# A change to a kernel

A Trainium2 kernel in Tile for eight cores. Each change is traced through the code before it is run; then its result is given, and at the end why.

## The inputs

From the reference program:

~~~python
kernel_name = 'mk_decoder_preln_d1_seqx_r8_08f2de'
~~~

The reference program's inputs, by name, type and shape, before any split over the cores:

~~~text
x: bfloat16 [16, 128, 256]
ctx_2048: bfloat16 [16, 128, 256]
L0_attn_wq: bfloat16 [256, 256]
L0_attn_bq: bfloat16 [256]
L0_attn_wk: bfloat16 [256, 256]
L0_attn_bk: bfloat16 [256]
L0_attn_wv: bfloat16 [256, 256]
L0_attn_bv: bfloat16 [256]
L0_attn_wo: bfloat16 [256, 256]
L0_attn_bo: bfloat16 [256]
L0_xattn_Wq: bfloat16 [128, 128]
L0_xattn_bq: bfloat16 [128]
L0_xattn_Wk: bfloat16 [128, 128]
L0_xattn_bk: bfloat16 [128]
L0_xattn_Wv: bfloat16 [128, 128]
L0_xattn_bv: bfloat16 [128]
L0_xattn_Wo: bfloat16 [128, 128]
L0_xattn_bo: bfloat16 [128]
L0_ffn_Wr: bfloat16 [32, 256]
L0_ffn_br: bfloat16 [32]
L0_ffn_W1: bfloat16 [32, 128, 256]
L0_ffn_W2: bfloat16 [32, 256, 128]
L0_ffn_Ws1: bfloat16 [256, 256]
L0_ffn_Ws2: bfloat16 [256, 256]
~~~

## The kernel

This version passes the check below. Parts that the changes do not touch are left out, as marked.

~~~python
from contextlib import ExitStack
from concourse import mybir
from concourse.masks import make_identity
S3 = ("core_a", "core_b", "hbm")
DT = mybir.dt.bfloat16
F32 = mybir.dt.float32
I32 = mybir.dt.int32
ACT = mybir.ActivationFunctionType
OP = mybir.AluOpType
AX = mybir.AxisListType
ENG = mybir.EngineType
SELF_SCALE = 1.0 / 16.0
# ... lines 13 to 21 left out
def kernel(tc, ins, outs):
    nc = tc.nc
    out = outs[0]
    V, A, G, T, SY = nc.vector, nc.scalar, nc.gpsimd, nc.tensor, nc.sync
    with ExitStack() as st:
# ... lines 27 to 33 left out
        def wtile(name, shape, dt=DT, bufs=2):
            return wp.tile(shape, dt, name=name, tag=name, bufs=bufs)
        def bank(tag, name, dt=F32):
            n = 512 if dt == F32 else 1024
            if tag == "sc":
                return ps.tile([128, 2, n], dt, name=name, tag="sc", bufs=2)[:, 0, :]
            return ps.tile([128, n], dt, name=name, tag=tag, bufs=2 if tag == "mm" else 1)
        def pair(name):
            return ps.tile([128, 2, 512], F32, name=name, tag="sc", bufs=2)
        rows = lambda n: ins[n].rearrange("(a n) -> a n", a=1)
        cols = lambda n: ins[n].rearrange("(n a) -> n a", a=1)
        sq = lambda n: ins[n].rearrange("(c p) o -> p c o", p=128)
        xs = ctile("xs", [128, 2, 256])
        cx = ctile("cx", [128, 2, 256])
        wq, wk, wv, wo = [ctile(n, [128, 2, 256]) for n in ("wq", "wk", "wv", "wo")]
        bqk = ctile("bqk", [128, 2, 2])
        brow = ctile("brow", [128, 4, 256])
        w1s = ctile("w1s", [128, 4, 256])
        w2s = ctile("w2s", [128, 4, 2, 128])
        xw = ctile("xw", [128, 4, 128])
        xb = ctile("xb", [128, 3])
        wr = ctile("wr", [32, 256])
        s1 = ctile("s1", [128, 2, 256])
        s2 = ctile("s2", [128, 2, 256])
        warm = ctile("warm", [128, 512])
        A.preload_act_table_set("natural_log_exp_and_others")
        V.memset(warm[:], 0.0)
        V.memset(brow[:], 0.0)
        SY.dma_start(out=xs[:], in_=ins["x"].rearrange("b t d -> t b d"))
        A.dma_start(out=wq[:], in_=sq("L0_attn_wq"))
        SY.dma_start(out=wk[:], in_=sq("L0_attn_wk"))
# ... lines 65 to 78 stand in the diff
        pwarm = bank("y", "pwarm")
        for i in range(8):
            T.matmul(pwarm[:], warm[:, 0:128], warm[:], start=True, stop=True)
        ident = ctile("ident", [128, 128])
        make_identity(nc, ident[:])
        e0 = ctile("e0", [128, 128])
        G.memset(e0[:], 1.0)
        G.affine_select(out=e0[:], in_=e0[:], pattern=[[0, 128]], compare_op=OP.is_equal, fill=0.0, base=0, channel_multiplier=1)
        def blockmask(name, w, j):
            nb = 128 // w
            t = ctile(name + "t", [128, nb], F32)
            G.memset(t[:], 1.0)
            G.affine_select(out=t[:], in_=t[:], pattern=[[-w, nb]], compare_op=OP.is_ge, fill=0.0, base=0, channel_multiplier=1)
            G.affine_select(out=t[:], in_=t[:], pattern=[[w, nb]], compare_op=OP.is_ge, fill=0.0, base=w - 1, channel_multiplier=-1)
            r = ctile(name, [128, j], F32)
            V.tensor_reduce(out=r[:], in_=t[:].rearrange("p (i j) -> p j i", j=j), axis=AX.X, op=OP.add)
            return r
        m16 = blockmask("m16", 16, 2)
        m8 = blockmask("m8", 8, 4)
        va = [ctile(f"va{b}", [128, 16, 17]) for b in range(2)]
        G.memset(va[0][:], 1.0)
        G.dma_start(out=wo[:], in_=sq("L0_attn_wo"))
        G.dma_start(out=brow[0:1, 1, :], in_=rows("L0_attn_bo"))
        G.dma_start(out=xb[:, 0:1], in_=cols("L0_xattn_bk"))
        G.dma_start(out=brow[0:1, 2, 0:128], in_=rows("L0_xattn_bv"))
        G.dma_start(out=xb[:, 1:2], in_=cols("L0_xattn_bq"))
        G.dma_start(out=xb[:, 2:3], in_=cols("L0_xattn_bo"))
        G.dma_start(out=brow[0:1, 3, 0:32], in_=rows("L0_ffn_br"))
        G.memset(va[1][:], 1.0)
        kx = ctile("kx", [128, 2, 256])
        kxe = ctile("kxe", [128, 4, 2, 256])
        vx = ctile("vx", [128, 2, 2, 16, 9])
        G.memset(vx[:], 1.0)
        tie = ctile("tie", [128, 32], F32)
# ... lines 113 to 119 left out
        x1 = [ctile(f"x1_{b}", [128, 256], F32) for b in range(2)]
        x2 = [ctile(f"x2_{b}", [128, 256], F32) for b in range(2)]
        rall = ctile("rall", [128, 96], F32)
        def moments(src):
            s6 = wtile("s6", [128, 6], F32, 4)
            V.bn_stats(out=s6[:], in_=src)
            mv = wtile("mv", [128, 2], F32, 4)
            V.bn_aggr(out=mv[:], in_=s6[:])
            return mv
        def rstd(mv, eng):
            rs = wtile("rs", [128, 1], F32, 4)
            ve = wtile("ve", [128, 1], F32, 4)
            if eng is G:
                G.tensor_tensor(out=ve[:], in0=mv[:, 1:2], in1=eps[:], op=OP.add)
                G.tensor_tensor(out=rs[:], in0=ve[:], in1=mhalf[:], op=OP.pow)
            else:
                A.activation(ve[:], mv[:, 1:2], ACT.Ln, bias=eps[:])
                A.activation(rs[:], ve[:], ACT.Exp, scale=-0.5)
            return rs
        def centered(src, mv, name):
            xc = wtile(name, [128, 256])
            V.tensor_scalar(out=xc[:], in0=src, scalar1=mv[:, 0:1], scalar2=None, op0=OP.subtract)
            return xc
        def transpose2(xn, name, tag):
            p = bank(tag, "p_" + name, DT)
            for c in range(2):
                T.transpose(p[:, c * 128:(c + 1) * 128], xn[:, c * 128:(c + 1) * 128], ident[:])
            xT = wtile(name, [128, 2, 128])
            V.tensor_copy(xT[:].rearrange("p a b -> p (a b)"), p[:, 0:256])
            return xT
        def safe_probs(s, n, w, scale, pt):
            mx = wtile("fmx", [128, n], F32)
            V.tensor_reduce(out=mx[:], in_=s, axis=AX.X, op=OP.max)
            V.tensor_scalar(out=mx[:], in0=mx[:], scalar1=-scale, scalar2=None, op0=OP.mult)
            pn = wtile("fpn", [128, 512])
            for i in range(n):
                A.activation(pn[:, i * w:(i + 1) * w], s[:, i, :], ACT.Exp, bias=mx[:, i:i + 1], scale=scale)
            m = n * w // 128
            pp = bank("mm", "fpp", DT)
# ... lines 159 to 250 stand in the diff
                    o = (b * 2 + kc) * 128
# ... lines 252 to 271 stand in the diff
                for kc in range(2):
                    for i2 in range(2):
                        i = ip * 2 + i2
                        T.matmul(s[:, i2, kc * 256:(kc + 1) * 256], kxe[32 * i:32 * i + 32, j, self.b, kc * 128:(kc + 1) * 128], self.qx[32 * i:32 * i + 32, :], start=True, stop=True)
                pt = wtile("pt", [128, 2, 2, 2, 128], bufs=4)
                A.activation(pt[:].rearrange("p i k c q -> p (i k c q)"), s[:].rearrange("p i f -> p (i f)"), ACT.Exp, scale=CROSS_SCALE)
                self.pts[u] = pt
            def values(self, u):
                if self.po is None:
                    self.po = bank(self.tag, "pox")
                pov = self.po[:, 0:288].rearrange("p (c h e) -> p c h e", c=2, h=16)
                j, ip = divmod(u, 2)
                pt = self.pts.pop(u)
                for i2 in range(2):
                    h = (ip * 2 + i2) * 4 + j
                    for qc in range(2):
                        for kc in range(2):
                            T.matmul(pov[:, qc, h, :], pt[:, i2, kc, qc, :], vx[:, self.b, kc, h, :], start=kc == 0, stop=kc == 1)
            def safe(self):
                self.po = bank(self.tag, "pox")
                pov = self.po[:, 0:288].rearrange("p (c h e) -> p c h e", c=2, h=16)
                for j in range(4):
                    for i in range(4):
                        h = i * 4 + j
                        s = bank("mm", "fs")
                        for qc in range(2):
                            T.matmul(s[:, qc * 256:(qc + 1) * 256], self.qx[32 * i:32 * i + 32, qc * 128:(qc + 1) * 128], kxe[32 * i:32 * i + 32, j, self.b, :], start=True, stop=True)
                        pt = wtile("fpt", [128, 4, 128])
                        safe_probs(s[:].rearrange("p (c k) -> p c k", c=2), 2, 256, CROSS_SCALE, pt[:].rearrange("p a q -> p (a q)"))
                        for qc in range(2):
                            for kc in range(2):
                                T.matmul(pov[:, qc, h, :], pt[:, qc * 2 + kc, :], vx[:, self.b, kc, h, :], start=kc == 0, stop=kc == 1)
            def norm(self):
                po = self.po
                ri = rall[:, 32 + self.b * 32:64 + self.b * 32]
                V.reciprocal(ri.rearrange("p (c h) -> p c h", c=2), po[:, 0:288].rearrange("p (c h e) -> p c h e", c=2, h=16)[:, :, :, 8])
                self.on = wtile("onx", [128, 32, 8])
                V.tensor_tensor(out=self.on[:], in0=po[:, 0:288].rearrange("p (g e) -> p g e", e=9)[:, :, 0:8], in1=ri.unsqueeze(2).broadcast_to([128, 32, 8]), op=OP.mult)
            def turn(self):
                self.oT = transpose2(self.on[:].rearrange("p g e -> p (g e)"), "oTx", self.tag)
            def project(self):
                pw = bank(self.tag, "p_xo")
                T.matmul(pw[:, 0:256], xwT[:, 3, :], self.oT[:].rearrange("p c q -> p (c q)"), start=True, stop=True)
                V.scalar_tensor_tensor(out=x2[self.b][:], in0=pw[:, 0:256], scalar=xb[:, 2:3], in1=x1[self.b][:], op0=OP.add, op1=OP.add)
        w1o = ctile("w1o", [128, 1024])
        w2o = ctile("w2o", [128, 1024])
        w1a = ctile("w1a", [128, 8, 1024])
        w2a = ctile("w2a", [128, 8, 1024])
        wrT = ctile("wrT", [128, 2, 32])
# ... lines 321 to 352 stand in the diff
        class Moe:
            def __init__(self, b, tag, eng):
# ... lines 355 to 361 stand in the diff
                self.rs = rstd(self.mv, self.eng)
            def turn(self, tag):
                self.xT = transpose2(self.xc, "x3T", tag)
            def logits(self, tag):
                pl = bank(tag, "p_l")
                for c in range(2):
                    T.matmul(pl[:, 0:32], self.xT[:, c, :], wrT[:, c, :], start=c == 0, stop=c == 1)
                self.zz = wtile("zz", [128, 32], F32)
                V.scalar_tensor_tensor(out=self.zz[:], in0=pl[:, 0:32], scalar=self.rs[:], in1=brb[:], op0=OP.mult, op1=OP.add)
                self.ez = wtile("ez", [128, 32], F32)
                A.activation(self.ez[:], self.zz[:], ACT.Exp, scale=-1.0)
            def scores(self):
                ez = self.ez
                V.tensor_scalar(out=ez[:], in0=ez[:], scalar1=1.0, scalar2=None, op0=OP.add)
                self.sg = wtile("sg", [128, 32], F32)
                V.reciprocal(self.sg[:], ez[:])
            def groups(self):
                key = wtile("key", [128, 8, 4], F32)
                V.tensor_tensor(out=key[:].rearrange("p g f -> p (g f)"), in0=self.sg[:], in1=tie[:], op=OP.mult)
# ... lines 381 to 405 left out
            def inv_var(self):
                self.r2 = wtile("r2f", [128, 1], F32)
                V.tensor_scalar(out=self.r2[:], in0=self.mv[:, 1:2], scalar1=1e-5, scalar2=None, op0=OP.add)
                V.reciprocal(self.r2[:], self.r2[:])
                self.r2b = wtile("r2b", [128, 1])
                V.tensor_copy(self.r2b[:], self.r2[:])
            def gates(self):
                pgt = bank("mm", "p_gt", DT)
                T.transpose(pgt[:, 0:128], self.gq[:].rearrange("p r e -> p (r e)"), ident[:])
                self.gT = wtile("gT", [128, 128])
                V.tensor_copy(self.gT[:], pgt[:, 0:128])
            def shared(self):
                ph = bank("mm", "p_sh")
                for h in range(2):
                    for c in range(2):
                        T.matmul(ph[:, h * 128:(h + 1) * 128], s1T[:, h, c, :], self.xT[:, c, :], start=c == 0, stop=c == 1)
                T.matmul(ph[:, 256:384], self.r2b[:].broadcast_to([128, 128]), ident[:], start=True, stop=True)
                r = wtile("rsh", [128, 2, 128])
                V.tensor_scalar(out=r[:].rearrange("p h t -> p (h t)"), in0=ph[:, 0:256], scalar1=0.0, scalar2=None, op0=OP.max)
                rr = wtile("rsh2", [128, 2, 128])
                V.tensor_tensor(out=rr[:], in0=r[:], in1=ph[:, 256:384].unsqueeze(1).broadcast_to([128, 2, 128]), op=OP.mult)
                V.tensor_tensor(out=self.sqa[:, 32:34, :], in0=r[:], in1=rr[:], op=OP.mult)
            def hidden_mm(self, g, ph):
# ... lines 429 to 467 stand in the diff
                    T.matmul(self.py[:, 0:256], self.sqa[:, 32 + h, :], s2T[:, h, :], start=h == 0, stop=False)
            def out(self, g):
                for i in range(g, g + 2):
                    for e in range(4):
                        T.matmul(self.py[:, 0:256], self.a[i][:, e * 128:(e + 1) * 128], w2a[:, i, e * 256:(e + 1) * 256], start=False, stop=i == 7 and e == 3)
            def finish(self):
                nat = lambda t: t.rearrange("p (d c) -> p d c", c=2)
                V.tensor_tensor(out=nat(ys[self.b][:]), in0=self.py[:, 0:256].rearrange("p (c d) -> p d c", c=2), in1=nat(x2[self.b][:]), op=OP.add)
            def all(self):
                self.center()
                self.turn("mm")
                self.inv_var()
                self.logits("mm")
                self.scores()
# ... lines 482 to 494 stand in the diff
            with tc.collective(replica_groups=GROUPS, shared_outs=[ev[b][:]], sems=1) as cc:
                cc.remote_dma_broadcast_einops(ev[b][:], ys[b][:], remote_sem=cc.sems[0], repeat="R p f -> S p R f")
                cc.wait_inc(cc.sems[0], 16, acquire=[ev[b][:]])
            SY.dma_start(out=out.rearrange("(r b) t d -> b t r d", b=2)[b], in_=ev[b][:])
        fl = ctile("fl", [128, 1])
        fls = ctile("fls", [128, 4], F32)
        fle = ctile("fle", [128, 8, 4], F32)
        fli = ctile("fli", [128, 1], I32)
        def flag(tag):
            ok = wtile("ok", [128, 96], F32)
            ok2 = wtile("ok2", [128, 96], F32)
            cnt = wtile("cnt", [128, 1], F32)
            V.tensor_scalar(out=ok[:], in0=rall[:], scalar1=1e-30, scalar2=None, op0=OP.is_ge)
            V.scalar_tensor_tensor(out=ok2[:], in0=rall[:], scalar=1e30, in1=ok[:], op0=OP.is_le, op1=OP.mult, accum_out=cnt[:])
            V.tensor_scalar(out=fl[:], in0=cnt[:], scalar1=-1.0, scalar2=96.0, op0=OP.mult, op1=OP.add)
            p = bank(tag, "p_f")
            T.matmul(p[:, 0:1], ones[:], fl[:], start=True, stop=True)
            V.tensor_copy(fls[:], p[:, 0:1].broadcast_to([128, 4]))
            with tc.collective(replica_groups=GROUPS, shared_outs=[fle[:]], sems=1) as cc:
                cc.remote_dma_broadcast_einops(fle[:], fls[:], remote_sem=cc.sems[0], repeat="R p f -> S p R f")
                cc.wait_inc(cc.sems[0], 16, acquire=[fle[:]])
        def flag_total():
# ... lines 517 to 543 stand in the diff
            c0.values(7)
            c0.norm()
            c1.scores(2)
            c1.values(0)
            c0.turn()
            c1.scores(3)
            c1.values(1)
            c0.project()
            c1.scores(4)
            c1.values(2)
            m0.center()
            m0.inv_var()
            c1.scores(5)
            c1.values(3)
            m0.turn("mm")
            c1.scores(6)
# ... lines 560 to 644 stand in the diff
                c.project()
                Moe(b, "y", G).all()
                send(b)
~~~

## The check

Each version is built for the chip and then run in the instruction-level simulator with its race detector on. The run must end, and the outputs must be finite and agree with the reference within bounds. A version can fail by a data race, a semaphore race, a deadlock, NaN or inf, wrong values, a read of memory that it has not written, or a refusal by the build. The simulator fills memory that was never written with NaN and refuses most reads of bytes that still belong to an earlier tile. Tile gives a tile its slot at its first write; tiles of one tag take their slots in the order in which the code first writes them, while other ready work may be reordered; a deadlock over slots is found when the kernel is built. The race detector takes semaphore waits and drains, with what follows from them, as order. Queue order serves between TensorE's matmuls and transposes, except in the row-tile case below; on another engine it does not order a compute instruction's write after an earlier compute instruction's read, whatever the distance. It also counts as data races, when nothing orders them, two engines on one PSUM bank and 32-partition quadrant, reads included; two matmuls from different row tiles of one tiling mode into one bank and quadrant; and two Pool instructions in which different Q7 cores both read or both write the same 16 partitions, the cores being counted from each operand's start partition. A wait on an engine's compute instruction covers its earlier compute instructions. Most reads of SBUF or PSUM bytes last written under another tensor's name are refused, padding included.

## Change 1, to the kernel above

~~~diff
--- before.py
+++ after.py
@@ -65,14 +65,14 @@
         A.dma_start(out=wv[:], in_=sq("L0_attn_wv"))
         SY.dma_start(out=bqk[:, 0, :], in_=ins["L0_attn_bq"].rearrange("(c p) -> p c", p=128))
         SY.dma_start(out=bqk[:, 1, :], in_=ins["L0_attn_bk"].rearrange("(c p) -> p c", p=128))
-        A.dma_start(out=w1s[:], in_=ins["L0_ffn_W1"].rearrange("e m d -> m e d"))
-        A.dma_start(out=w2s[:], in_=ins["L0_ffn_W2"].rearrange("e (p c) m -> p e c m", p=128))
         SY.dma_start(out=brow[0:1, 0, :], in_=rows("L0_attn_bv"))
         for i, n in enumerate(("Wk", "Wv")):
             SY.dma_start(out=xw[:, i, :], in_=ins["L0_xattn_" + n][:, :])
         SY.dma_start(out=cx[:], in_=ins["ctx_2048"].rearrange("b f s -> f b s"))
+        SY.dma_start(out=w1s[:], in_=ins["L0_ffn_W1"].rearrange("e m d -> m e d"))
         for i, n in ((2, "Wq"), (3, "Wo")):
             SY.dma_start(out=xw[:, i, :], in_=ins["L0_xattn_" + n][:, :])
+        SY.dma_start(out=w2s[:], in_=ins["L0_ffn_W2"].rearrange("e (p c) m -> p e c m", p=128))
         SY.dma_start(out=wr[:], in_=ins["L0_ffn_Wr"][:, :])
         SY.dma_start(out=s1[:], in_=ins["L0_ffn_Ws1"].rearrange("(h p) d -> p h d", p=128))
         SY.dma_start(out=s2[:], in_=ins["L0_ffn_Ws2"].rearrange("(p c) o -> p c o", p=128))
@@ -159,92 +159,96 @@
             for i in range(m):
                 T.transpose(pp[:, i * 128:(i + 1) * 128], pn[:, i * 128:(i + 1) * 128], ident[:])
             V.tensor_copy(pt, pp[:, 0:m * 128])
-        def self_head(b, tag):
-            mv = moments(xs[:, b, :])
-            rs = rstd(mv, A)
-            xn = wtile("xn1", [128, 256])
-            V.tensor_scalar(out=xn[:], in0=xs[:, b, :], scalar1=mv[:, 0:1], scalar2=rs[:], op0=OP.subtract, op1=OP.mult)
-            xT = transpose2(xn, "x1T", tag)
-            pq = []
-            for n, w in (("p_q", wq), ("p_k", wk)):
-                p = bank("mm", n)
-                pq.append(p)
+        class Self:
+            def __init__(self, b, tag):
+                self.b, self.tag, self.pts, self.po = b, tag, {}, None
+            def moments(self):
+                self.mv = moments(xs[:, self.b, :])
+            def norm(self):
+                rs = rstd(self.mv, A)
+                self.xn = wtile("xn1", [128, 256])
+                V.tensor_scalar(out=self.xn[:], in0=xs[:, self.b, :], scalar1=self.mv[:, 0:1], scalar2=rs[:], op0=OP.subtract, op1=OP.mult)
+            def turn(self):
+                self.xT = transpose2(self.xn, "x1T", self.tag)
+            def qk(self):
+                pq = []
+                for n, w in (("p_q", wq), ("p_k", wk)):
+                    p = bank("mm", n)
+                    pq.append(p)
+                    for c in range(2):
+                        for d in range(2):
+                            T.matmul(p[:, c * 128:(c + 1) * 128], w[:, d, c * 128:(c + 1) * 128], self.xT[:, d, :], start=d == 0, stop=d == 1)
+                self.kT = wtile("kT", [128, 2, 128])
+                self.qb = wtile("qb", [128, 2, 2, 128])
                 for c in range(2):
-                    for d in range(2):
-                        T.matmul(p[:, c * 128:(c + 1) * 128], w[:, d, c * 128:(c + 1) * 128], xT[:, d, :], start=d == 0, stop=d == 1)
-            kT = wtile("kT", [128, 2, 128])
-            qb = wtile("qb", [128, 2, 2, 128])
-            for c in range(2):
-                V.scalar_tensor_tensor(out=qb[:, c], in0=pq[0][:, c * 128:(c + 1) * 128].unsqueeze(1).broadcast_to([128, 2, 128]), scalar=bqk[:, 0, c:c + 1], in1=m16[:].unsqueeze(2).broadcast_to([128, 2, 128]), op0=OP.add, op1=OP.mult)
-                if b == 0:
-                    A.activation(kT[:, c, :], pq[1][:, c * 128:(c + 1) * 128], ACT.Identity, bias=bqk[:, 1, c:c + 1])
-                else:
-                    V.tensor_scalar(out=kT[:, c, :], in0=pq[1][:, c * 128:(c + 1) * 128], scalar1=bqk[:, 1, c:c + 1], scalar2=None, op0=OP.add)
-            return qb, kT, xT
-        def self_v(b, tag, xT):
-            pv = bank(tag, "p_v")
-            for d in range(2):
-                T.matmul(pv[:, 0:256], xT[:, d, :], wv[:, d, :], start=d == 0, stop=False)
-            T.matmul(pv[:, 0:256], e0[:], brow[:, 0, :], start=False, stop=True)
-            V.tensor_copy(va[b][:, :, 0:16], pv[:, 0:256].rearrange("p (h e) -> p h e", h=16))
-        def self_units(b, tag, qb, kT, xT, safe=False):
-            if safe:
-                self_v(b, tag, xT)
-                po = bank(tag, "po")
+                    V.scalar_tensor_tensor(out=self.qb[:, c], in0=pq[0][:, c * 128:(c + 1) * 128].unsqueeze(1).broadcast_to([128, 2, 128]), scalar=bqk[:, 0, c:c + 1], in1=m16[:].unsqueeze(2).broadcast_to([128, 2, 128]), op0=OP.add, op1=OP.mult)
+                    if self.b == 0:
+                        A.activation(self.kT[:, c, :], pq[1][:, c * 128:(c + 1) * 128], ACT.Identity, bias=bqk[:, 1, c:c + 1])
+                    else:
+                        V.tensor_scalar(out=self.kT[:, c, :], in0=pq[1][:, c * 128:(c + 1) * 128], scalar1=bqk[:, 1, c:c + 1], scalar2=None, op0=OP.add)
+            def v(self):
+                pv = bank(self.tag, "p_v")
+                for d in range(2):
+                    T.matmul(pv[:, 0:256], self.xT[:, d, :], wv[:, d, :], start=d == 0, stop=False)
+                T.matmul(pv[:, 0:256], e0[:], brow[:, 0, :], start=False, stop=True)
+                V.tensor_copy(va[self.b][:, :, 0:16], pv[:, 0:256].rearrange("p (h e) -> p h e", h=16))
+            def scores(self, c):
+                s = pair("s")
+                for ip in range(2):
+                    for i2 in range(2):
+                        i = ip * 2 + i2
+                        T.matmul(s[:, i2, ip * 256:(ip + 1) * 256], self.kT[32 * i:32 * i + 32, c, :], self.qb[32 * i:32 * i + 32, c, :, :].rearrange("p j q -> p (j q)"), start=True, stop=True)
+                pt = wtile("pt", [128, 2, 2, 2, 128], bufs=4)
+                self.pts[c] = pt
+                A.activation(pt[:].rearrange("p a b j q -> p (a b j q)"), s[:].rearrange("p a f -> p (a f)"), ACT.Exp, scale=SELF_SCALE)
+            def values(self, c):
+                if self.po is None:
+                    self.po = bank(self.tag, "po")
+                pt = self.pts.pop(c)
+                for i in range(4):
+                    for j in range(2):
+                        h = c * 8 + i * 2 + j
+                        T.matmul(self.po[:, h * 17:h * 17 + 17], pt[:, i % 2, i // 2, j, :], va[self.b][:, h, :], start=True, stop=True)
+            def safe(self):
+                self.v()
+                self.po = bank(self.tag, "po")
                 for c in range(2):
                     for i in range(4):
                         s = bank("mm", "fs")
                         for j in range(2):
-                            T.matmul(s[:, j * 128:(j + 1) * 128], qb[32 * i:32 * i + 32, c, j, :], kT[32 * i:32 * i + 32, c, :], start=True, stop=True)
+                            T.matmul(s[:, j * 128:(j + 1) * 128], self.qb[32 * i:32 * i + 32, c, j, :], self.kT[32 * i:32 * i + 32, c, :], start=True, stop=True)
                         pt = wtile("fpt", [128, 4, 128])
                         safe_probs(s[:, 0:256].rearrange("p (j k) -> p j k", j=2), 2, 128, SELF_SCALE, pt[:, 0:2, :].rearrange("p j q -> p (j q)"))
                         for j in range(2):
                             h = c * 8 + i * 2 + j
-                            T.matmul(po[:, h * 17:h * 17 + 17], pt[:, j, :], va[b][:, h, :], start=True, stop=True)
-                return po
-            pts = []
-            for ip in range(2):
-                s = pair("s")
+                            T.matmul(self.po[:, h * 17:h * 17 + 17], pt[:, j, :], va[self.b][:, h, :], start=True, stop=True)
+            def divide(self):
+                pov = self.po[:, 0:272].rearrange("p (h e) -> p h e", h=16)
+                ri = rall[:, self.b * 16:(self.b + 1) * 16]
+                V.reciprocal(ri, pov[:, :, 16])
+                self.on = wtile("on", [128, 256])
+                V.tensor_tensor(out=self.on[:].rearrange("p (h e) -> p h e", h=16), in0=pov[:, :, 0:16], in1=ri.unsqueeze(2).broadcast_to([128, 16, 16]), op=OP.mult)
+            def turn_o(self):
+                self.oT = transpose2(self.on, "oT", self.tag)
+            def project(self):
+                pw = bank(self.tag, "p_wo")
+                T.matmul(pw[:, 0:256], e0[:], brow[:, 1, :], start=True, stop=False)
                 for c in range(2):
-                    for i2 in range(2):
-                        i = ip * 2 + i2
-                        T.matmul(s[:, i2, c * 256:(c + 1) * 256], kT[32 * i:32 * i + 32, c, :], qb[32 * i:32 * i + 32, c, :, :].rearrange("p j q -> p (j q)"), start=True, stop=True)
-                pt = wtile("pt", [128, 2, 2, 2, 128], bufs=4)
-                pts.append(pt)
-                A.activation(pt[:].rearrange("p i c j q -> p (i c j q)"), s[:].rearrange("p i f -> p (i f)"), ACT.Exp, scale=SELF_SCALE)
-                if ip == 0:
-                    self_v(b, tag, xT)
-            po = bank(tag, "po")
-            for ip in range(2):
-                for i2 in range(2):
-                    for c in range(2):
-                        for j in range(2):
-                            h = c * 8 + (ip * 2 + i2) * 2 + j
-                            T.matmul(po[:, h * 17:h * 17 + 17], pts[ip][:, i2, c, j, :], va[b][:, h, :], start=True, stop=True)
-            return po
-        def self_tail(b, tag, po):
-            pov = po[:, 0:272].rearrange("p (h e) -> p h e", h=16)
-            ri = rall[:, b * 16:(b + 1) * 16]
-            V.reciprocal(ri, pov[:, :, 16])
-            on = wtile("on", [128, 256])
-            V.tensor_tensor(out=on[:].rearrange("p (h e) -> p h e", h=16), in0=pov[:, :, 0:16], in1=ri.unsqueeze(2).broadcast_to([128, 16, 16]), op=OP.mult)
-            oT = transpose2(on, "oT", tag)
-            pw = bank(tag, "p_wo")
-            T.matmul(pw[:, 0:256], e0[:], brow[:, 1, :], start=True, stop=False)
-            for c in range(2):
-                T.matmul(pw[:, 0:256], oT[:, c, :], wo[:, c, :], start=False, stop=c == 1)
-            V.tensor_tensor(out=x1[b][:], in0=pw[:, 0:256], in1=xs[:, b, :], op=OP.add)
+                    T.matmul(pw[:, 0:256], self.oT[:, c, :], wo[:, c, :], start=False, stop=c == 1)
+                V.tensor_tensor(out=x1[self.b][:], in0=pw[:, 0:256], in1=xs[:, self.b, :], op=OP.add)
         xwT = ctile("xwT", [128, 4, 128])
-        def xkv():
+        def x_weights():
             p = bank("mm", "p_xw", DT)
             for i in range(4):
                 T.transpose(p[:, i * 128:(i + 1) * 128], xw[:, i, :], ident[:])
             V.tensor_copy(xwT[:].rearrange("p a b -> p (a b)"), p[:, 0:512])
+        def x_keys():
             p = bank("mm", "p_kx")
             T.matmul(p[:], xwT[:, 0, :], cx[:].rearrange("p b s -> p (b s)"), start=True, stop=True)
             A.activation(kx[:].rearrange("p b s -> p (b s)"), p[:], ACT.Identity, bias=xb[:, 0:1])
-            for j in range(4):
-                V.tensor_scalar(out=kxe[:, j].rearrange("p b s -> p (b s)"), in0=kx[:].rearrange("p b s -> p (b s)"), scalar1=m8[:, j:j + 1], scalar2=None, op0=OP.mult)
+        def x_mask(j):
+            V.tensor_scalar(out=kxe[:, j].rearrange("p b s -> p (b s)"), in0=kx[:].rearrange("p b s -> p (b s)"), scalar1=m8[:, j:j + 1], scalar2=None, op0=OP.mult)
+        def x_values():
             p = bank("mm", "p_vx")
             for b in range(2):
                 for kc in range(2):
@@ -252,20 +256,20 @@
                     T.matmul(p[:, o:o + 128], cx[:, b, kc * 128:(kc + 1) * 128], xwT[:, 1, :], start=True, stop=False)
                     T.matmul(p[:, o:o + 128], e0[:], brow[:, 2, 0:128], start=False, stop=True)
             A.copy(vx[:].rearrange("p b k h e -> p (b k h) e")[:, :, 0:8], p[:].rearrange("p (g e) -> p g e", e=8))
-        def cross_head(b, eng):
-            mv = moments(x1[b][:])
-            xc = centered(x1[b][:], mv, "xn2")
-            rs = rstd(mv, eng)
-            wqs = wtile("wqs", [128, 128])
-            V.tensor_scalar(out=wqs[:], in0=xwT[:, 2, :], scalar1=rs[:], scalar2=None, op0=OP.mult)
-            p = bank("mm", "p_xq")
-            T.matmul(p[:, 0:256], wqs[:], xc[:], start=True, stop=True)
-            qx = wtile("xqx", [128, 256])
-            V.tensor_scalar(out=qx[:], in0=p[:, 0:256], scalar1=xb[:, 1:2], scalar2=None, op0=OP.add)
-            return qx
         class Cross:
-            def __init__(self, b, tag, qx):
-                self.b, self.tag, self.qx, self.pts, self.po = b, tag, qx, {}, None
+            def __init__(self, b, tag, eng):
+                self.b, self.tag, self.eng, self.pts, self.po = b, tag, eng, {}, None
+            def center(self):
+                self.mv = moments(x1[self.b][:])
+                self.rs = rstd(self.mv, self.eng)
+                self.xc = centered(x1[self.b][:], self.mv, "xn2")
+            def query(self):
+                wqs = wtile("wqs", [128, 128])
+                V.tensor_scalar(out=wqs[:], in0=xwT[:, 2, :], scalar1=self.rs[:], scalar2=None, op0=OP.mult)
+                p = bank("mm", "p_xq")
+                T.matmul(p[:, 0:256], wqs[:], self.xc[:], start=True, stop=True)
+                self.qx = wtile("xqx", [128, 256])
+                V.tensor_scalar(out=self.qx[:], in0=p[:, 0:256], scalar1=xb[:, 1:2], scalar2=None, op0=OP.add)
             def scores(self, u):
                 j, ip = divmod(u, 2)
                 s = pair("s")
@@ -321,32 +325,36 @@
         s1T = ctile("s1T", [128, 2, 2, 128])
         s2T = ctile("s2T", [128, 2, 256])
         brb = ctile("brb", [128, 32], F32)
-        def gather(src, dst, every):
-            p = bank("sc", "p_w", DT)
+        def gather_turn(src, dst):
+            p = bank("mm", "p_w", DT)
             for i in range(8):
                 T.transpose(p[:, i * 128:(i + 1) * 128], src[:, i * 128:(i + 1) * 128], ident[:])
             for i in range(0, 1024, 512):
                 A.copy(dst[:, i:i + 512], p[:, i:i + 512])
+        def gather(dst, every):
             with tc.collective(replica_groups=GROUPS, shared_outs=[every[:]], sems=1) as cc:
                 cc.remote_dma_broadcast_einops(every[:], dst[:], remote_sem=cc.sems[0], repeat="R p f -> S p R f")
                 cc.wait_inc(cc.sems[0], 16, acquire=[every[:]])
-        def ffn_weights():
+        def router_weights():
             p = bank("mm", "p_wr", DT)
             for c in range(2):
                 T.transpose(p[:, c * 32:(c + 1) * 32], wr[:, c * 128:(c + 1) * 128], ident[0:32, 0:32])
-            A.copy(wrT[:].rearrange("p a b -> p (a b)"), p[:, 0:64])
+            V.tensor_copy(wrT[:].rearrange("p a b -> p (a b)"), p[:, 0:64])
+            p = bank("mm", "p_br")
+            T.matmul(p[:, 0:32], e0[:], brow[:, 3, 0:32], start=True, stop=True)
+            V.tensor_copy(brb[:], p[:, 0:32])
+            V.tensor_scalar(out=tie[:], in0=tie[:], scalar1=-(2.0 ** -22), scalar2=1.0, op0=OP.mult, op1=OP.add)
+        def shared_weights(k):
             p = bank("mm", "p_ws", DT)
             for h in range(2):
                 for c in range(2):
                     o = (h * 2 + c) * 128
-                    T.transpose(p[:, o:o + 128], s1[:, h, c * 128:(c + 1) * 128], ident[:])
-                    T.transpose(p[:, 512 + o:512 + o + 128], s2[:, c, h * 128:(h + 1) * 128], ident[:])
-            A.copy(s1T[:].rearrange("p a b c -> p (a b c)"), p[:, 0:512])
-            A.copy(s2T[:].rearrange("p a b -> p (a b)"), p[:, 512:1024])
-            p = bank("mm", "p_br")
-            T.matmul(p[:, 0:32], e0[:], brow[:, 3, 0:32], start=True, stop=True)
-            A.copy(brb[:], p[:, 0:32])
-            V.tensor_scalar(out=tie[:], in0=tie[:], scalar1=-(2.0 ** -22), scalar2=1.0, op0=OP.mult, op1=OP.add)
+                    src = s1[:, h, c * 128:(c + 1) * 128] if k == 0 else s2[:, c, h * 128:(h + 1) * 128]
+                    T.transpose(p[:, o:o + 128], src, ident[:])
+            if k == 0:
+                V.tensor_copy(s1T[:].rearrange("p a b c -> p (a b c)"), p[:, 0:512])
+            else:
+                V.tensor_copy(s2T[:].rearrange("p a b -> p (a b)"), p[:, 0:512])
         ys = [ctile(f"ys{b}", [128, 256]) for b in range(2)]
         ev = [ctile(f"ev{b}", [128, 8, 256]) for b in range(2)]
         flat4 = lambda t, g: t[:, g * 4:g * 4 + 4, :].rearrange("p a b -> p (a b)")
@@ -355,7 +363,7 @@
                 self.b, self.tag, self.eng = b, tag, eng
                 self.sqa = wtile("sqa", [128, 34, 128])
                 self.gb = wtile("gb", [128, 32, 128])
-                self.a = {}
+                self.a, self.ph, self.r, self.pg = {}, {}, {}, {}
             def center(self):
                 self.mv = moments(x2[self.b][:])
                 self.xc = centered(x2[self.b][:], self.mv, "xn3")
@@ -429,39 +437,32 @@
                 for e in range(4):
                     for c in range(2):
                         T.matmul(ph[:, e * 128:(e + 1) * 128], w1a[:, g, (e * 2 + c) * 128:(e * 2 + c + 1) * 128], self.xT[:, c, :], start=c == 0, stop=c == 1)
-            def hidden(self, g, relu):
-                ph = bank("mm", "p_h")
-                self.hidden_mm(g, ph)
-                r = wtile("r", [128, 512], bufs=4)
-                if relu is A:
-                    A.activation(r[:], ph[:], ACT.Relu)
-                else:
-                    V.tensor_scalar(out=r[:], in0=ph[:], scalar1=0.0, scalar2=None, op0=OP.max)
-                return r
-            def square(self, g, r, eng):
-                eng.tensor_tensor(out=flat4(self.sqa, g), in0=r[:], in1=r[:], op=OP.mult)
-            def hidden2(self, g):
+            def hidden(self, g):
                 ph = pair("ph")
                 for i in range(2):
                     self.hidden_mm(g + i, ph[:, i, :])
-                r = wtile("r2", [128, 2, 512], bufs=3)
-                A.activation(r[:].rearrange("p i f -> p (i f)"), ph[:].rearrange("p i f -> p (i f)"), ACT.Relu)
-                return r
-            def square2(self, g, r, engs):
-                for i in range(2):
-                    self.square(g + i, r[:, i, :], engs[i])
+                self.ph[g] = ph
+            def relu(self, g):
+                self.r[g] = wtile("r2", [128, 2, 512], bufs=4)
+                A.activation(self.r[g][:].rearrange("p i f -> p (i f)"), self.ph[g][:].rearrange("p i f -> p (i f)"), ACT.Relu)
+            def square(self, g, i, eng):
+                r = self.r[g][:, i, :]
+                eng.tensor_tensor(out=flat4(self.sqa, g + i), in0=r, in1=r, op=OP.mult)
             def spread(self, g):
                 pg = [bank("mm", "p_g") for _ in range(2)]
                 for e in range(4):
                     for i in range(2):
                         r0, ee = 32 * ((g + i) % 4), (g + i) * 4 + e
                         T.matmul(pg[i][:, e * 128:(e + 1) * 128], ident[r0:r0 + 32, r0 + ee:r0 + ee + 1].broadcast_to([32, 128]), self.gT[r0:r0 + 32, :], start=True, stop=True)
-                for i in range(2):
-                    A.copy(flat4(self.gb, g + i), pg[i][:])
-            def apply(self, g):
-                for i in range(g, g + 2):
-                    self.a[i] = wtile("a", [128, 512], bufs=8)
-                    V.tensor_tensor(out=self.a[i][:], in0=flat4(self.sqa, i), in1=flat4(self.gb, i), op=OP.mult)
+                self.pg[g], self.pg[g + 1] = pg
+            def copy(self, i):
+                A.copy(flat4(self.gb, i), self.pg[i][:])
+            def apply(self, i):
+                self.a[i] = wtile("a", [128, 512], bufs=8)
+                V.tensor_tensor(out=self.a[i][:], in0=flat4(self.sqa, i), in1=flat4(self.gb, i), op=OP.mult)
+            def apply_psum(self, i):
+                self.a[i] = wtile("a", [128, 512], bufs=8)
+                V.tensor_tensor(out=self.a[i][:], in0=flat4(self.sqa, i), in1=self.pg[i][:], op=OP.mult)
             def out_shared(self):
                 self.py = bank(self.tag, "py")
                 for h in range(2):
@@ -482,13 +483,18 @@
                 self.groups()
                 self.weights()
                 self.shared()
-                for g in range(8):
-                    self.square(g, self.hidden(g, A), G)
+                for g in range(0, 8, 2):
+                    self.hidden(g)
+                    self.relu(g)
+                    for i in range(2):
+                        self.square(g, i, G)
                 self.gates()
                 self.out_shared()
                 for g in range(0, 8, 2):
                     self.spread(g)
-                    self.apply(g)
+                    for i in range(2):
+                        self.copy(g + i)
+                        self.apply(g + i)
                     self.out(g)
                 self.finish()
         def send(b):
@@ -517,27 +523,66 @@
             tot = wtile("tot", [128, 1], F32)
             V.tensor_reduce(out=tot[:], in_=fle[:, :, 0], axis=AX.X, op=OP.add)
             V.tensor_copy(fli[:], tot[:])
-        with tc.high_priority():
-            h0 = self_head(0, "o")
-            po0 = self_units(0, "o", *h0)
-        gather(w1s[:].rearrange("p e d -> p (e d)"), w1o, w1a)
-        po1 = self_units(1, "y", *self_head(1, "y"))
-        xkv()
-        with tc.high_priority():
-            self_tail(0, "o", po0)
-            c0 = Cross(0, "o", cross_head(0, A))
-        gather(w2s[:].rearrange("p e c m -> p (e c m)"), w2o, w2a)
-        self_tail(1, "y", po1)
-        ffn_weights()
-        c1 = Cross(1, "y", cross_head(1, G))
-        c0.scores(0)
-        c0.scores(1)
-        for u in range(2, 8):
-            c0.scores(u)
-            c0.values(u - 2)
-        m0 = Moe(0, "o", G)
-        m1 = Moe(1, "y", A)
+        a0, a1 = Self(0, "o"), Self(1, "y")
+        c0, c1 = Cross(0, "o", A), Cross(1, "y", G)
+        m0, m1 = Moe(0, "o", G), Moe(1, "y", A)
         with tc.manual_schedule(engines={ENG.PE, ENG.DVE, ENG.Activation}):
+            a0.moments()
+            a0.norm()
+            a1.moments()
+            a0.turn()
+            a1.norm()
+            a0.qk()
+            a1.turn()
+            a0.scores(0)
+            a0.v()
+            a0.scores(1)
+            x_weights()
+            a1.qk()
+            a0.values(0)
+            a1.scores(0)
+            a1.v()
+            a0.values(1)
+            a0.divide()
+            gather_turn(w1s[:].rearrange("p e d -> p (e d)"), w1o)
+            a0.turn_o()
+            a1.scores(1)
+            x_keys()
+            a0.project()
+            x_values()
+            c0.center()
+            gather_turn(w2s[:].rearrange("p e c m -> p (e c m)"), w2o)
+            x_mask(0)
+            a1.values(0)
+            c0.query()
+            a1.values(1)
+            c0.scores(0)
+            c0.scores(1)
+            gather(w1o, w1a)
+            gather(w2o, w2a)
+            x_mask(1)
+            a1.divide()
+            c0.scores(2)
+            c0.values(0)
+            a1.turn_o()
+            c0.scores(3)
+            x_mask(2)
+            c0.values(1)
+            a1.project()
+            c0.scores(4)
+            x_mask(3)
+            c1.center()
+            c0.values(2)
+            router_weights()
+            c0.scores(5)
+            c0.values(3)
+            c1.query()
+            c0.scores(6)
+            c0.values(4)
+            shared_weights(0)
+            c0.scores(7)
+            c0.values(5)
+            shared_weights(1)
             c1.scores(0)
             c0.values(6)
             c1.scores(1)
@@ -560,85 +605,130 @@
             m0.logits("mm")
             c1.values(4)
             m0.scores()
-            r0 = m0.hidden(0, V)
             c1.scores(7)
             c1.values(5)
-            m0.square(0, r0, G)
             m0.groups()
-            r1 = m0.hidden(1, V)
-            m0.square(1, r1, G)
+            m0.hidden(0)
+            c1.values(6)
             m0.weights()
-            c1.values(6)
-            r2 = m0.hidden(2, A)
             c1.values(7)
-            r3 = m0.hidden(3, A)
+            m0.relu(0)
+            m0.hidden(2)
+            m0.square(0, 0, G)
+            m0.square(0, 1, G)
             c1.norm()
-            m0.square(2, r2, G)
+            m0.relu(2)
+            c1.turn()
             m0.gates()
-            c1.turn()
-            m0.square(3, r3, G)
-            r4 = m0.hidden2(4)
+            m0.square(2, 0, G)
+            m0.square(2, 1, G)
+            m0.hidden(4)
+            m0.relu(4)
+            m0.square(4, 0, G)
             c1.project()
             m0.spread(0)
-            r6 = m0.hidden2(6)
+            m0.copy(0)
+            m0.copy(1)
+            m0.hidden(6)
             m1.mv = moments(x2[1][:])
             m1.xc = centered(x2[1][:], m1.mv, "xn3")
-            m0.square2(4, r4, (V, G))
+            m0.relu(6)
+            m0.square(4, 1, V)
+            m1.turn("y")
+            m0.apply(0)
+            m0.apply(1)
+            m0.spread(2)
+            m0.shared()
+            m1.rs = rstd(m1.mv, A)
+            m0.copy(2)
+            m0.copy(3)
+            m0.square(6, 0, V)
+            m0.square(6, 1, G)
             m1.inv_var()
-            m0.shared()
-            m1.turn("sc")
-            m0.apply(0)
-            m0.spread(2)
-            m1.rs = rstd(m1.mv, A)
             m0.out_shared()
-            m1.logits("sc")
-            m0.square2(6, r6, (V, G))
             m0.out(0)
+            m1.logits("mm")
+            m0.apply(2)
+            m0.apply(3)
+            m1.hidden(0)
+            m0.spread(4)
             m1.scores()
-            m0.apply(2)
-            r0 = m1.hidden2(0)
+            m0.copy(4)
+            m0.copy(5)
+            m0.out(2)
+            m1.relu(0)
             m1.groups()
-            m0.spread(4)
-            m0.out(2)
+            m0.apply(4)
+            m0.apply(5)
+            m1.square(0, 0, G)
+            m1.square(0, 1, G)
+            m1.hidden(2)
+            m0.spread(6)
             m1.weights()
-            m1.square2(0, r0, (V, G))
-            m0.apply(4)
-            r2 = m1.hidden2(2)
-            m0.spread(6)
+            m0.copy(6)
+            m0.copy(7)
             m0.out(4)
+            m0.apply(6)
+            m0.apply(7)
+            m1.relu(2)
             m1.gates()
-            m1.square2(2, r2, (V, G))
-            m0.apply(6)
-            r4 = m1.hidden2(4)
-            m1.spread(0)
+            m1.square(2, 0, G)
+            m1.square(2, 1, G)
+            m1.hidden(4)
             m0.out(6)
             m0.finish()
-            m1.square2(4, r4, (V, G))
+            m1.spread(0)
+            m1.copy(0)
+            m1.copy(1)
+            m1.relu(4)
+            m1.square(4, 0, V)
+            m1.square(4, 1, V)
+            m1.hidden(6)
             m1.apply(0)
-            r6 = m1.hidden2(6)
+            m1.apply(1)
+            m1.shared()
             m1.spread(2)
-            m1.shared()
-            m1.apply(2)
-            flag("sc")
-            m1.square2(6, r6, (V, G))
+            m1.relu(6)
+            m1.square(6, 0, V)
+            m1.square(6, 1, V)
+            m1.copy(2)
+            m1.copy(3)
+            flag("mm")
             m1.out_shared()
             m1.out(0)
+            m1.apply(2)
+            m1.apply(3)
             m1.spread(4)
+            m1.out(2)
+            m1.copy(4)
+            m1.copy(5)
             m1.apply(4)
-            m1.out(2)
+            m1.apply(5)
             m1.spread(6)
+            m1.out(4)
+            m1.copy(6)
+            m1.apply_psum(7)
             m1.apply(6)
-            m1.out(4)
             m1.out(6)
             flag_total()
             m1.finish()
-        send(0)
+            send(0)
         send(1)
         bad = nc.values_load(fli[0:1, 0:1], min_val=0, max_val=8 * 128 * 96)
         with tc.If(bad != 0):
             for b in range(2):
-                self_tail(b, "o", self_units(b, "o", *self_head(b, "o"), safe=True))
-                c = Cross(b, "o", cross_head(b, G))
+                a = Self(b, "o")
+                a.moments()
+                a.norm()
+                a.turn()
+                a.qk()
+                a.safe()
+                a.divide()
+                a.turn_o()
+                a.project()
+                c = Cross(b, "o", G)
+                c.center()
+                c.query()
                 c.safe()
                 c.norm()
                 c.turn()
~~~

### Trace

1. The diff, in order.
   - DMA hunk: `w1s` and `w2s` loads move from the ACT queue to the SP queue. Targets unchanged.
   - `self_head`, `self_v`, `self_units`, `self_tail` become class `Self`. Tags `mm`, `sc`, `o`/`y`, `pt`. `scores` now runs per `c`, with a new layout inside the pair.
   - `xkv` splits into `x_weights`, `x_keys`, `x_mask`, `x_values`; `cross_head` becomes `center` and `query`.
   - `gather` splits; its PSUM tile moves from `sc` to `mm`.
   - `ffn_weights` becomes `router_weights` and `shared_weights(k)`; copies move from ACT to DVE.
   - `Moe`: `hidden` always uses a pair; `relu`, `square`, `copy`, `apply` are separate; `apply_psum` is new; `r2` goes from 3 to 4 buffers.
   - Schedule: nearly everything, with `send(0)`, goes inside `tc.manual_schedule`.

2. DMA move. Both loads still write `w1s[:]` and `w2s[:]` under the same names before `gather_turn` reads them. Plain HWDGE loads are legal on SP as on ACT. Completion is awaited through a semaphore that Tile generates, so a new place in the queue changes timing only.

3. `Self.scores(c)`. The lines are `i = ip * 2 + i2` and `T.matmul(s[:, i2, ip * 256:(ip + 1) * 256], self.kT[32 * i:32 * i + 32, c, :], self.qb[32 * i:32 * i + 32, c, :, :]...)`. `pair` gives `[128, 2, 512]` fp32; each `i2` is 2048 bytes, one bank. The four trips for c=0:
   - ip=0, i2=0: i=0, partitions 0–31, bank 0, columns 0–255.
   - ip=0, i2=1: i=1, partitions 32–63, bank 1, columns 0–255.
   - ip=1, i2=0: i=2, partitions 64–95, bank 0, columns 256–511.
   - ip=1, i2=1: i=3, partitions 96–127, bank 1, columns 256–511.

   The stationary operand is [32, 128], so every output covers 128 partitions, all four quadrants.

4. Did the old code do the same? It wrote `s[:, i2, c * 256:(c + 1) * 256]` with `ip` fixed per pair. For ip=0, bank 0 took i=0 for both `c`, and bank 1 took i=1. One bank saw one row tile. `Cross.scores`, unchanged, keeps that form: `kc` selects the columns and `i2` the bank, with `ip` fixed.

5. Now bank 0 takes row tile 0 and then row tile 64; bank 1 takes 32 and then 96. All four are K=32 matmuls, of one tiling mode. Does anything order trip 1 against trip 3? Between them stands only trip 2, another matmul without a reader. The sole reader, `A.activation(pt...)`, comes after all four. No semaphore wait lies between them, and the slot was claimed once for the whole tile.

   Queue order is the remaining candidate. The Trainium skill's PSUM page says that different row tiles may not access one PSUM bank at the same time and that software must synchronise them; it measured two such writes raising the collision error or giving wrong sums. Tile gives two TensorE instructions queue order only, which does not serve across row tiles. The check counts precisely this pair. Disjoint columns do not help, because the conflict is by bank and quadrant. `tc.manual_schedule` fixes the order of issue and adds no visible wait.

6. Could the data layout also be wrong? `values(c)` reads `pt[:, i % 2, i // 2, j, :]` for h = c*8+i*2+j. For i=2: index (0, 1), columns 256–511 of bank 0, written at ip=1, i2=0. The values agree, so the layout change is consistent apart from the race.

7. Slots early on, for a build deadlock. `pt` has 4 buffers: a0(0), a0(1), a1(0), a1(1), then `c0.scores(0)` needs `a0.values(0)`, issued before it. `c0.scores(3)` needs `a1.values(1)`, also issued. On `o`: p_x1T, p_v, po, p_oT, p_wo, pox, p_oTx and so on, each read before the next first write. On `y` the same holds through `a1.project` before `c1.values(0)`. No cycle appears.

8. Slots in the `mm` tag. `m0.spread(2)` takes both slots, and `m0.shared()` writes p_sh before `m0.copy(2)` stands in the code. Is that a cycle? PE waits for ACT's `copy(2)`. Ahead of it on ACT is `rstd(m1.mv, A)`, which needs only the earlier DVE `moments`; `copy(2)` needs the matmuls of `spread(2)`, ahead of `shared` on PE. ACT can proceed, so PE is released. DVE's wait in `shared` comes after that. `m1.logits("mm")` then needs `copy(3)`, reached the same way. The later spreads have their copies in front of the next `mm` tile.

9. `sc` pairs: `m0.hidden(4)` follows `relu(0)` and `relu(2)`; `m1.hidden(0)` follows m0's `relu(4)` and `relu(6)`. `r2` with 4 buffers: m1's first needs m0's squares of group 0, issued long before. `a` with 8: `m1.apply(0)` needs `m0.out(0)`, issued. These close.

10. `apply_psum(7)`: DVE with in0 in SBUF and in1 fp32 PSUM, a single PSUM tensor, legal; pg[7] is written by `spread(6)`. In `spread`, each bank pg[i] takes one r0, so one row tile: for g=6, r0 is 64 and 96 in separate banks. The GpSimd squares use SBUF only. `shared_weights` halves each fill 512 of 1024 bf16 columns and read exactly those.

11. `send(0)` after `m1.finish()` reads `ys[0]`, written by `m0.finish()`. The bodies of `eps`, `ones` and `GROUPS` are left out.

12. Weighing: the build shows no cycle or illegal operand in the printed lines. The first `a0.scores(0)` issues two matmuls of different row tiles into one bank and quadrant with nothing between, on every schedule, and before any other doubtful place. A data race on a PSUM bank is to be expected.

Verdict before the run: it fails with a data race (chance of passing: 4 in 100).

### Result

The version failed with a data race.

~~~text
concourse.bass_interp.WorkerRaceCondition: Worker process crashed during simulation: 1 (exit code 1), 2 (exit code 1), 3 (exit code 1), 4 (exit code 1), 5 (exit code 1), 6 (exit code 1), 7 (exit code 1), 8 (exit code 1)
Worker 1 raised bass_rust.PsumBankConflict: PSUM bank conflict (core 0): PE WRITE(s_265) and the earlier PE WRITE(s_265) both use PSUM bank 4, partitions 0-31, and nothing orders them: the earlier instruction is PE instruction #42 and engine PE is only synchronized with PE instructions through #36. PSUM collision: two Tensor Engine matmuls from different row tiles (stationary operands at SBUF partitions 0 and 64, tiling mode 32x128) write the same PSUM bank quadrant (partitions 0-127 and 0-127) without ordering. The PE array runs different row tiles of one tiling mode concurrently; on trn2 thi [cut]
Prior Instruction I-266 :  PE Matmult wait:S[DVE_88]>=14 out=[dt.float32@s_265_set:[[1024, 128], [1, 256]]] in=[dt.bfloat16@qb_255_set:[[512, 32], [1, 256]], dt.bfloat16@kT_254_set:[[256, 32], [1, 128]]] start_tensor_calc=True stop_tensor_calc=True tile_size=(32, 128) tile_position=(0, 0) ldweights=False  layer=timed_kernel
Current Instruction I-268 :  PE Matmult out=[dt.float32@s_265_set+256:[[1024, 128], [1, 256]]] in=[dt.bfloat16@qb_255_set+32768:[[512, 32], [1, 256]], dt.bfloat16@kT_254_set+16384:[[256, 32], [1, 128]]] start_tensor_calc=True stop_tensor_calc=True tile_size=(32, 128) tile_position=(64, 0) ldweights=False  layer=timed_kernel
Prior Instruction Traceback:
File "kernel.py", line 537, in kernel
a0.scores(0)
File "kernel.py", line 200, in scores
T.matmul(s[:, i2, ip * 256:(ip + 1) * 256], self.kT[32 * i:32 * i + 32, c, :], self.qb[32 * i:32 * i + 32, c, :, :].rearrange("p j q -> p (j q)"), start=True, stop=True)
~~~

## Trying a fix

Step 5 found it: I-266 and I-268 are its trips 1 and 3, stationary partitions 0 and 64, both in bank 4 of `s_265`; the message is cut after that. A repair must give each bank one row tile, so each unit takes a fixed `ip`, with `c` selecting columns.

~~~diff
--- before.py
+++ after.py
@@ -193,21 +193,22 @@
                 T.matmul(pv[:, 0:256], e0[:], brow[:, 0, :], start=False, stop=True)
                 V.tensor_copy(va[self.b][:, :, 0:16], pv[:, 0:256].rearrange("p (h e) -> p h e", h=16))
-            def scores(self, c):
+            def scores(self, ip):
                 s = pair("s")
-                for ip in range(2):
+                for c in range(2):
                     for i2 in range(2):
                         i = ip * 2 + i2
-                        T.matmul(s[:, i2, ip * 256:(ip + 1) * 256], self.kT[32 * i:32 * i + 32, c, :], self.qb[32 * i:32 * i + 32, c, :, :].rearrange("p j q -> p (j q)"), start=True, stop=True)
+                        T.matmul(s[:, i2, c * 256:(c + 1) * 256], self.kT[32 * i:32 * i + 32, c, :], self.qb[32 * i:32 * i + 32, c, :, :].rearrange("p j q -> p (j q)"), start=True, stop=True)
                 pt = wtile("pt", [128, 2, 2, 2, 128], bufs=4)
-                self.pts[c] = pt
+                self.pts[ip] = pt
                 A.activation(pt[:].rearrange("p a b j q -> p (a b j q)"), s[:].rearrange("p a f -> p (a f)"), ACT.Exp, scale=SELF_SCALE)
-            def values(self, c):
+            def values(self, ip):
                 if self.po is None:
                     self.po = bank(self.tag, "po")
-                pt = self.pts.pop(c)
-                for i in range(4):
-                    for j in range(2):
-                        h = c * 8 + i * 2 + j
-                        T.matmul(self.po[:, h * 17:h * 17 + 17], pt[:, i % 2, i // 2, j, :], va[self.b][:, h, :], start=True, stop=True)
+                pt = self.pts.pop(ip)
+                for i2 in range(2):
+                    for c in range(2):
+                        for j in range(2):
+                            h = c * 8 + (ip * 2 + i2) * 2 + j
+                            T.matmul(self.po[:, h * 17:h * 17 + 17], pt[:, i2, c, j, :], va[self.b][:, h, :], start=True, stop=True)
             def safe(self):
                 self.v()
~~~

Within a pair, bank `i2` now receives only row tile `ip * 2 + i2`, and reuse of a pair's slot waits for the activation that read it. The two `values` units still cover all 16 heads once, and `qk` has filled both halves before either unit. Tiles, sizes and call order stay the same. What remains is a later fault that this early race hid. Chance of passing: 87 in 100.

The patched version passed the check.

The pass confirms one row tile per bank in each pair, and no later fault showed; the patched version was not run on a chip. The message's bank 4 is a bank of PSUM: the tile `s_265` spans only two banks, and both matmuls write its first. The patch cures the fault. It gives up units by `c`: a first `scores` now needs both halves of `qb` and `kT`. "A repair must give each bank one row tile" is too strong, since a semaphore wait between the two matmuls would also order them. The printed code shows no other place to mend.

## Why change 1 failed

The rule is on the Trainium skill's PSUM page: different row tiles of one tiling mode may not write one bank and quadrant at the same time, and software must synchronise them. By the terms of the check, queue order does not serve there. Before the change `ip` was fixed for each pair, which kept one row tile to a bank. A chip would be harmed: that page records error 1004 at four or more fp32 columns per matmul, and these have 256.

The trace in hindsight. The forecast was right. Step 5 decided it, on the layout worked out in step 3. Step 8's order holds: on PE `shared` waits for `copy(2)`, whose ACT predecessors do not need it.

Step 6's finding that the layout was otherwise consistent could not show in a run that stopped here. The patched version, where only `scores` and `values` differ, settles the doubts of steps 7 to 11 on slots, operands and `send(0)` for the simulator, including the left-out `eps`, `ones` and `GROUPS` that step 11 noted.

To carry over. When matmuls on partition slices are regrouped over a PSUM tile, list for each bank the stationary start partitions that write it before its next reader; two different row tiles of one tiling mode whose outputs share a quadrant, with no semaphore wait or explicit drain between to order them, are a collision, even at disjoint columns.
